# A change to a kernel

A Trainium2 kernel in raw Bass. Each change is traced through the code before it is run; then its result is given, and at the end why.

## The inputs

The reference program's inputs, by name, type and shape:

~~~text
L0_attn_x: float32 [8, 512, 128]
L0_attn_Wq: float32 [128, 128]
L0_attn_bq: float32 [128]
L0_attn_Wk: float32 [128, 128]
L0_attn_bk: float32 [128]
L0_attn_Wv: float32 [128, 128]
L0_attn_bv: float32 [128]
L0_attn_Wo: float32 [128, 128]
L0_attn_bo: float32 [128]
L0_ffn_W1: float32 [8, 128, 512]
L0_ffn_b1: float32 [8, 512]
L0_ffn_W2: float32 [8, 512, 128]
L0_ffn_b2: float32 [8, 128]
L0_ffn_Wr: float32 [128, 8]
L0_ffn_br: float32 [8]
L1_attn_Wq: float32 [128, 128]
L1_attn_Wk: float32 [128, 128]
L1_attn_Wv: float32 [128, 128]
L1_attn_Wo: float32 [128, 128]
L1_ffn_router_w: float32 [16, 128]
L1_ffn_router_b: float32 [16]
L1_ffn_w1: float32 [16, 128, 512]
L1_ffn_b1: float32 [16, 512]
L1_ffn_w2: float32 [16, 512, 128]
L1_ffn_b2: float32 [16, 128]
~~~

## The kernel

This version passes the check below. Parts that the changes do not touch are left out, as marked.

~~~python
from contextlib import ExitStack
import concourse.bass as bass
import numpy as np
from concourse import mybir
ALU = mybir.AluOpType
ACT = mybir.ActivationFunctionType
F32 = mybir.dt.float32
BF16 = mybir.dt.bfloat16
I32 = mybir.dt.int32
U32 = mybir.dt.uint32
AX_X = mybir.AxisListType.X
P = 128
D = 128
BATCHES, SEQ = 8, 512
TOKENS = BATCHES * SEQ
NT = TOKENS // P
GT = SEQ // P
NG = NT // GT
# ... lines 19 to 26 left out
E1, S1 = 16, CAPACITY // P
MAIN, SHORT = 3, S1 - 3
MOE = [dict(E=E0, S=1, tiles=TOKENS * 2 // P + E0 - 1),
       dict(E=E0, S=S0, tiles=TOKENS * 2 // (S0 * P) + E0 - 1)] + [dict(E=E1, S=MAIN, tiles=2 * E1)] * 2
assert CAPACITY == S1 * P and NG * E1 == P
PAIRS = 2 * TOKENS
REGION = 2 * TOKENS
PADDING = float(2 ** 20)
SPARE = MOE[1]["tiles"] * S0 * P - PAIRS
SPARE_AT = E0 * REGION - SPARE
assert SPARE_AT >= (E0 - 1) * REGION + TOKENS + S0 * P and SPARE >= MOE[0]["tiles"] * P - PAIRS
ROW = D + 1
UP, DOWN = FC * P, FC * D
STAY = DOWN + FC + D
WROW = UP + STAY
FFN0, ATTN, FFN1, LINATTN = range(4)
SUBLAYERS = [FFN0, ATTN, FFN0, FFN1, LINATTN, FFN1]
PARTS = 3
PRODUCTS = PARTS * PARTS
QK_ROWS = PRODUCTS * HD
STACK = 96
M_ROW = QK_ROWS
HALF = 64
GROUPS = NG * 4
QK_RING = 4
HI_RING = 3
AHEAD = 2
V_RING = 2
VCOLS = 2 * (HD + 1)
VPAIR = 3 * (HD + 1)
# ... lines 57 to 63 stand in the diff
PAIR = 2
BLOCKS = 20
FRONTS = 4
ROOTS = NG - 2
KNOWN, MET = 4, 5
SOON = 25
UPS = 6
DEEP = 4
LEAD = 4
BEGUN = 6
assert SOON <= -(-(KNOWN * GT * P * 2 - E0 * (P - 1)) // P)
assert BEGUN <= -(-(MET * GT * P * 2 - E0 * (S0 * P - 1)) // (S0 * P))
ARENA = 39740
RING_AT, BEHIND_AT, UPPER_AT, TURNED_AT = 12310, 26754, 28630, 33494
PLACES = [[RING_AT + UPS * UP, RING_AT + UPS * UP + STAY, BEHIND_AT, BEHIND_AT + STAY,
           UPPER_AT + 512, UPPER_AT + 2048, TURNED_AT, TURNED_AT + STAY], list(range(E0))]
assert RING * WROW >= UPS * UP + 2 * STAY
def constant_layout():
    at, out = 0, {}
    for name, n in [("ident", P), ("before", P), ("ones", P), ("tokid", NT), ("eoff", E1),
                    ("region", E1), ("spare", BLOCKS), ("segrow", NG * E0 + 1), ("segplace0", NG * E0), ("segplace1", NG * E0),
                    ("tile", 1), ("tilerow0", 1), ("tilerow1", 1), ("blockmask", D), ("headmask", HEADS),
                    ("rope_c", SEQ), ("rope_s", SEQ)]:
        out[name] = (at, n)
        at += n
# ... lines 89 to 109 left out
        put(f"tilerow{n}", p[:, None] * (MOE[n]["S"] * P))
# ... lines 111 to 119 left out
WEIGHTS = [("r0", E0), ("rb0", GT * E0), ("wq", D), ("wqr", D), ("wk", D), ("wkr", D), ("wv", D), ("wo", D),
           ("lq", D), ("lkv", 2 * D), ("lo", D), ("r1", E1),
# ... lines 122 to 129 left out
def build(nc, x_in, cst_in, w_in, ex0_in, ex1_in, out):
# ... lines 131 to 134 left out
    with ctx:
# ... lines 136 to 148 left out
        XT = sb("XT", [P, 2, SEQ])
        PS = ctx.enter_context(nc.psum_tensor("PS", [P, 8 * 512], F32))
        def bank(n, a=0, b=512):
            return PS[:, 512 * n + a:512 * n + b]
# ... lines 153 to 155 left out
        def wt(name):
            a, n = WL[name]
            return WT[:, a:a + n]
# ... lines 159 to 272 left out
        s_lg, s_lgc = sem("logits_done"), sem("logits_copied")
# ... lines 274 to 276 left out
        s_mask, s_rank = sem("chosen_ready"), sem("ranks_done")
# ... lines 278 to 315 left out
        s_lv, s_kv, s_bd = sem("lin_v_ready"), sem("kv_done"), sem("kv_masked")
        s_ln, s_lao, s_la, s_lat = sem("lin_num_done"), sem("lin_out_ready"), sem("lin_out_t"), sem("lin_at_copied")
        s_lo2, s_lres = sem("lin_wo_done"), sem("lin_residual_done")
        s_l1v, s_l1d, s_l1x = sem("lin_variance_ready"), sem("lin_deviation_ready"), sem("lin_rows_ready")
# ... lines 320 to 324 left out
        s_lmin, s_pl = sem("negative_part_ready"), sem("ranks_read")
# ... lines 326 to 435 left out
        def batch(n):
            return 0 <= n < NG
# ... lines 438 to 450 left out
        def _(sp):
# ... lines 452 to 545 left out
            def moe(L):
                f = ffn_of(L)
                m, T0 = moe_of(f), TILES0[ffn_of(L)]
                S, tiles, ex = m["S"], m["tiles"], ex_in[SUBLAYERS[L] == FFN1]
# ... lines 550 to 618 left out
                else:
                    for b in range(FRONTS, NG):
# ... lines 621 to 655 left out
        def _(pool):
# ... lines 657 to 669 left out
                S, tiles = m["S"], m["tiles"]
# ... lines 671 to 698 left out
                    for n in range(2 if tau < tiles - 4 else 0):
                        if carries(L) and place_of(L, sent // (2 * GT)) <= tau:
                            send_next(sent)
                            sent += 1
                if carries(L):
                    for n in range(sent, 2 * NT):
                        send_next(n)
            def linear(L):
                f = ffn_of(L + 1)
                def deviation_of(b, s_in, s_out, n):
                    a = [LN[:, k, b * GT:b * GT + GT] for k in range(12)]
                    pool.wait_ge(s_in, n)
                    chain(pool.tensor_tensor(a[9], a[6], a[7], ALU.pow))
                    chain(pool.tensor_tensor(a[10], a[9], a[9], ALU.mult))
                    chain(pool.tensor_tensor(a[11], a[10], a[6], ALU.mult))
                    chain(pool.tensor_scalar(a[10], a[11], -0.5, 1.5, ALU.mult, ALU.add))
                    pool.tensor_tensor(a[1], a[9], a[10], ALU.mult).then_inc(s_out, 1)
                def dispatch(r, half):
                    pool.wait_ge(s_row, NG * f + r + 1)
                    pool.wait_ge(s_slot, NG * f + r + 1)
                    for j in range(2 * half, 2 * half + 2):
                        t = r * GT + j
                        for k in range(2):
                            send(L + 1, t, k)
                pool.wait_ge(s_cleared2, 16 * E1)
# ... lines 724 to 731 stand in the diff
                        deviation_of(i, s_l2v, s_l2d, i + 1)
            def attention(L):
                def rotate(b):
                    pool.wait_ge(s_rope, 4 * b + 4)
                    pool.tensor_tensor(QF[:, :, :], QF[:, :, :], QT[:, :, :], ALU.add).then_inc(s_rot, 1)
                    pool.wait_ge(s_hi, b)
                    pool.tensor_tensor(QR[:, :, :], QF[:, :, :], QP[:, 0], ALU.subtract).then_inc(s_r1, 1)
                    pool.wait_ge(s_mid, b)
                    pool.tensor_tensor(QP[:, 2], QR[:, :, :], QP[:, 1], ALU.subtract).then_inc(s_lo, 1)
                pool.wait_ge(s_st1, 1)
                chain(pool.memset(SUM[:, 0], 0.0))
                for b in range(-EARLY // 4, NG + 1):
                    if batch(b - 4):
                        route_send(L + 1, b - 4, 16 * (b - 1) + 6)
                    if batch(b - 2):
                        route_rows(L + 1, b - 2)
                    if batch(b + 1) and b + 1 > 0:
                        rotate(b + 1)
                    if batch(b + 2) and b + 2 > 1:
                        deviations(b + 2)
                route_send(L + 1, NG - 3)
                route_send(L + 1, NG - 2)
                route_tags(L + 1, NG - 1)
                send_rows(L + 1, NG - 1)
# ... lines 756 to 839 left out
        def _(act):
            def open_rows():
                act.wait_ge(s_l1t, 1)
                act.activation(XT[:, 0, :], bank(7), ACT.Copy).then_inc(s_l1c, 1)
# ... lines 844 to 872 left out
            def route(L):
                def turned_rows(b):
# ... lines 875 to 877 left out
                    act.activation(XT[:, b % 2, :], bank(b % 2), ACT.Copy).then_inc(s_fc, 1)
# ... lines 879 to 908 left out
            def moe(L):
                f = ffn_of(L)
                m = moe_of(f)
                S, tiles = m["S"], m["tiles"]
# ... lines 913 to 921 left out
                def carried_rows(b):
                    act.wait_ge(s_ft, NG + b + 1)
                    act.activation(XT[:, b % 2, :], bank(7), ACT.Copy).then_inc(s_fc, 1)
# ... lines 925 to 930 left out
                def first_turned():
                    act.wait_ge(s_tr, 1)
                    act.activation(XT[:, 0, :], bank(7), ACT.Copy).then_inc(s_xt, 1)
# ... lines 934 to 939 left out
                for c in range(begin(L), last_step(L) + 1 if carries(L) else tiles):
# ... lines 941 to 963 left out
                    for b in range(FRONTS):
# ... lines 965 to 977 left out
            def attention(L):
                def front_rows(b):
                    act.wait_ge(s_tr, rows0(L) + b + 1)
                    act.activation(XT[:, 0, :], bank(7), ACT.Copy).then_inc(s_xt, 1)
# ... lines 982 to 988 left out
                def batch_rows(r, n=7):
                    act.wait_ge(s_tr2, r + 1)
                    act.activation(XT[:, 1, :], bank(n), ACT.Copy).then_inc(s_xt2, 1)
                def ranks(r, n=7):
                    act.wait_ge(s_rank, NG * ffn_of(L + 1) + r + 1)
                    act.activation(RKB[:, r % 2, :], bank(n, 0, GT * E0), ACT.Copy).then_inc(s_rk, 1)
                def last_deviation():
                    cols = slice((NG - 1) * GT, NG * GT)
                    act.wait_ge(s_v7, 1)
                    act.activation(LN[:, 8, cols], LN[:, 6, cols], ACT.Sqrt).then_inc(s_d7, 1)
# ... lines 999 to 1013 left out
                def out_rows(b):
                    act.wait_ge(s_ap, b + 1)
                    act.activation(AT[:, :], bank(7), ACT.Copy).then_inc(s_at, 1)
                def step(G, j):
# ... lines 1018 to 1021 left out
                    if j == 0 and g == 2 and batch(b - 1):
                        out_rows(b - 1)
# ... lines 1024 to 1029 left out
                    if j == 1 and G == GROUPS:
                        batch_rows(NG - 2, 0)
                    if j == 3 and g == 2 and batch(b + 2):
                        front_rows(b + 2)
# ... lines 1034 to 1038 left out
                    if j == 2 and g == 1 and batch(b - 2) and b - 2 != NG - 2:
                        batch_rows(b - 2)
# ... lines 1041 to 1049 left out
                out_rows(r)
                last_deviation()
                batch_rows(r)
# ... lines 1053 to 1059 left out
            def linear(L):
# ... lines 1061 to 1074 left out
                def front_centre(b):
                    if b >= FRONTS:
                        act.wait_ge(s_l1t, b - 1)
                        centre(XS[:, b % 2], b, s_l1v, s_l1m, b + 1 - FRONTS)
                def front_scale(b):
                    if b >= FRONTS:
                        scale(XS[:, b % 2], b, s_l1m, s_l1d, s_l1x, b + 1 - FRONTS)
                    elif b >= 2:
                        front_single(b)
                def front_rows(b):
                    act.wait_ge(s_l1t, b + 1)
                    act.wait_ge(s_lk, b)
                    if b == 1:
                        act.wait_ge(s_lq, 1)
                    act.activation(XT[:, 0, :], bank(0), ACT.Copy).then_inc(s_l1c, 1)
# ... lines 1090 to 1106 left out
                def out_rows(b):
                    act.wait_ge(s_la, b + 1)
                    act.activation(LAT[:, b % 2], bank(7), ACT.Copy).then_inc(s_lat, 1)
                def batch_centre(r):
                    centre(XR[:, 0, r * GT:r * GT + GT], r, s_l2v, s_l2m, r + 1)
                def last_root(r):
                    cols = slice(r * GT, r * GT + GT)
                    act.wait_ge(s_l2v, r + 1)
                    act.activation(LN[:, 2, cols], LN[:, 6, cols], ACT.Sqrt).then_inc(s_root, 1)
                def batch_scale(r):
                    if r >= ROOTS:
                        act.wait_ge(s_l2m, r + 1)
                        act.wait_ge(s_end, r + 1 - ROOTS)
                    scale(XR[:, 0, r * GT:r * GT + GT], r, s_l2m, s_l2d, s_l2x, min(r + 1, ROOTS))
                def batch_rows(r):
                    act.wait_ge(s_l2t, r + 1)
                    if r > 0:
                        act.wait_ge(s_lg, NG * f + r)
                    act.activation(XT[:, 1, :], bank(0), ACT.Copy).then_inc(s_l2c, 1)
                def second_rows(r):
                    act.wait_ge(s_l2x, r + 1)
                    act.activation(XR[:, 1, r * GT:r * GT + GT, 0:D], XR[:, 0, r * GT:r * GT + GT, 0:D], ACT.Copy)\
                       .then_inc(s_row, 1)
                def first_exps():
                    act.wait_ge(s_lmin, 1)
                    act.activation(LKE[:, 0], LKM[:, 0], ACT.Exp, scale=-1.0).then_inc(s_lke, 1)
                    act.wait_ge(s_lq, 1)
                    act.activation(LQM[:, 0], bank(1), ACT.Relu, scale=-1.0).then_inc(s_lmin, 1)
                    act.wait_ge(s_lmin, 2)
                    act.activation(LQE[:, 0], LQM[:, 0], ACT.Exp, scale=-1.0).then_inc(s_lqe, 1)
                first_exps()
                front_rows(1)
                for i in range(NG + 1):
                    if batch(i - 1):
                        if i - 1 >= ROOTS:
                            last_root(i - 1)
                        batch_centre(i - 1)
                    if batch(i + 1):
                        negative_parts(i + 1)
                    if batch(i - 1):
                        batch_scale(i - 1)
                    if batch(i + 1):
# ... lines 1149 to 1164 stand in the diff
                elif kind == ATTN:
                    attention(L)
                else:
                    linear(L)
            res = out.rearrange("(t p) d -> p t d", p=P)
            for b in range(NG):
                act.wait_ge(s_comb, NG * (len(FFNS) - 1) + b + 1)
                act.dma_start(res[:, b * GT:b * GT + GT, :], X[:, b * GT:b * GT + GT, :]).then_inc(s_out, 16)
        @block.tensor
        def _(pe):
            pe.wait_ge(s_cst, 16)
            def rank_tokens(out, b, E, n):
                pe.wait_ge(s_mask, n)
                m_ = MB[:, b % 2].rearrange("p a b -> p (a b)")[:, 0:GT * E]
                pe.matmul(out, before_bf[:, :], m_, start=True, stop=False)
                for j in range(GT - 1):
                    pe.matmul(out[:, E * (j + 1):E * GT].rearrange("p (a b) -> p a b", b=E), ones_bf[:, :],
                              m_[:, E * j:E * j + E].unsqueeze(1).to_broadcast((P, GT - 1 - j, E)),
                              start=False, stop=False)
                pe.matmul(out.rearrange("p (a b) -> p a b", b=E), ones_bf[:, :],
                          SUM[:, b, 0:E].unsqueeze(1).to_broadcast((P, GT, E)), start=False, stop=True)\
                  .then_inc(s_rank, 1)
            def count_first(L, out):
                pe.wait_ge(s_known, first_kind(ffn_of(L)) + 1)
                pe.matmul(out.rearrange("p (a b) -> p a b", b=E0), ones_bf[:, :],
                          SUM[:, 1:(MET if L else KNOWN) + 1, 0:E0], start=True, stop=True).then_inc(s_soon_counts, 1)
            def route(L):
                E = E0
                wr = wt("r0")
# ... lines 1194 to 1200 left out
                def logits(b):
                    u = b % 2
                    pe.wait_ge(s_fc, b + 1)
                    if b >= 2:
                        pe.wait_ge(s_lgc, b - 1)
                    for j in range(GT):
                        mm = pe.matmul(bank(2 + u, E * j, E * j + E), XT[:, u, P * j:P * j + P], wr,
                                       start=True, stop=True)
                    mm.then_inc(s_lg, 1)
# ... lines 1210 to 1213 left out
                logits(0)
                ranks(0)
                turn_rows(1)
                logits(1)
                for b in range(1, NG):
                    if b + 1 < NG:
                        turn_rows(b + 1)
                        logits(b + 1)
# ... lines 1222 to 1265 left out
            def moe(L):
                f = ffn_of(L)
                m = moe_of(f)
                E, S, tiles = m["E"], m["S"], m["tiles"]
# ... lines 1270 to 1293 left out
                def carried_logits(b):
                    pe.wait_ge(s_fc, NG + b + 1)
                    if b > 0:
                        pe.wait_ge(s_pl, b)
                    for j in range(GT):
                        mm = pe.matmul(bank(5, E1 * j, E1 * j + E1), XT[:, b % 2, P * j:P * j + P], wt("r1"),
# ... lines 1300 to 1308 left out
                def first_project(n):
# ... lines 1310 to 1313 left out
                    pe.matmul(bank(5 + n % 2 * 2), wt(("wq", "wqr", "wk", "wkr")[n]), XT[:, 0, :], start=True, stop=True)\
                      .then_inc(s_proj, 1)
                def first_values():
                    pe.wait_ge(s_rope, 3)
                    for a in range(GT):
                        mm = pe.matmul(bank(5, P * a, P * a + P), XT[:, 0, P * a:P * a + P], wt("wv"),
# ... lines 1320 to 1326 left out
                def open_keys_values():
                    pe.wait_ge(s_late, f - 1)
                    pe.wait_ge(s_l1c, 1)
                    for j in range(GT):
                        mm = pe.matmul(FIRST_KV[:, j // 2, j % 2], XT[:, 0, P * j:P * j + P], wt("lkv"),
# ... lines 1332 to 1376 left out
            def attention(L):
                def turn_front(b):
                    pe.wait_ge(s_xs, rows0(L) + b + 1)
                    for a in range(GT):
                        mm = pe.transpose(bank(7, P * a, P * a + P), XS[:, b % 2, a, :], ident)
                    mm.then_inc(s_tr, 1)
                def project_front(b, n):
                    if n == 0:
                        pe.wait_ge(s_xt, rows0(L) + b + 1)
                    pe.matmul(bank(7), wt(("wq", "wqr", "wk", "wkr")[n]), XT[:, 0, :], start=True, stop=True)\
                      .then_inc(s_proj, 1)
                def values_front(b):
                    for a in range(GT):
                        mm = pe.matmul(bank(7, P * a, P * a + P), XT[:, 0, P * a:P * a + P], wt("wv"),
# ... lines 1391 to 1429 left out
                def turn_out(b):
                    pe.wait_ge(s_td, 2 * b + 2)
                    for a in range(GT):
                        mm = pe.transpose(bank(7, P * a, P * a + P), AO[:, a, :], ident)
                    mm.then_inc(s_ap, 1)
                def project(b):
                    pe.wait_ge(s_at, b + 1)
                    for a in range(GT):
                        mm = pe.matmul(bank(7, P * a, P * a + P), AT[:, P * a:P * a + P], wt("wo"),
# ... lines 1439 to 1446 left out
                def route_logits(r, n=7):
                    pe.wait_ge(s_xt2, r + 1)
                    for a in range(GT):
                        mm = pe.matmul(bank(n, E0 * a, E0 * a + E0), XT[:, 1, P * a:P * a + P], wt("r0"),
# ... lines 1451 to 1454 left out
                def step(G, j, read):
# ... lines 1456 to 1482 left out
                    if j == 0 and g == 2 and batch(b - 2) and b - 2 != NG - 2:
                        pe.wait_ge(*read)
                        route_logits(b - 2)
                        read = (s_lgc, NG * fr + b - 1)
# ... lines 1487 to 1490 left out
                    if j == 2 and g == 2 and batch(b + 2):
                        pe.wait_ge(*read)
                        turn_front(b + 2)
# ... lines 1494 to 1511 left out
                    if j == 3 and g == 1 and batch(b - 1):
                        pe.wait_ge(*read)
                        turn_out(b - 1)
# ... lines 1515 to 1532 left out
                turn_out(r)
# ... lines 1534 to 1544 left out
                pe.wait_ge(s_lgc, NG * fr + NG)
# ... lines 1546 to 1551 left out
                    tile_outputs(fr, tau - 1)
                tile_outputs(fr, BEGUN - 1)
            def linear(L):
                f = ffn_of(L + 1)
                def turn_front(b):
                    pe.wait_ge(s_l1x, b + 1)
                    if b > 0:
                        pe.wait_ge(s_l1c, b)
                    if b >= 3:
                        pe.wait_ge(s_l2c, b - 2)
                    for j in range(GT):
                        mm = pe.transpose(bank(0, P * j, P * j + P), XS[:, b % 2, j, :], ident)
                    mm.then_inc(s_l1t, 1)
                def queries(b):
                    pe.wait_ge(s_l1c, b + 1)
                    if b > 0:
                        pe.wait_ge(s_lqf, b)
                    pe.matmul(bank(1), wt("lq"), XT[:, 0, :], start=True, stop=True).then_inc(s_lq, 1)
                def keys_values(b):
                    if b > 0:
                        pe.wait_ge(s_lkf, b)
                    for j in range(GT):
                        mm = pe.matmul(PS[:, 1024 + 256 * j:1280 + 256 * j], XT[:, 0, P * j:P * j + P], wt("lkv"),
                                       start=True, stop=True)
                    mm.then_inc(s_lk, 1)
# ... lines 1577 to 1586 stand in the diff
                    mm.then_inc(s_kv, 1)
                def numerators(b):
                    pe.wait_ge(s_bd, b + 1)
                    pe.wait_ge(s_lqf, b + 1)
                    if b > 0:
                        pe.wait_ge(s_lao, b)
                    for j in range(GT):
                        mm = pe.matmul(PS[:, 2560 + 256 * j:2560 + 256 * j + D + HEADS],
                                       LQF[:, b % 2, P * j:P * j + P], BD[:, b % 2, :], start=True, stop=True)
                    mm.then_inc(s_ln, 1)
                def turn_out(b):
                    pe.wait_ge(s_lao, b + 1)
                    if b > 0:
                        pe.wait_ge(s_lres, b)
                    for j in range(GT):
                        mm = pe.transpose(bank(7, P * j, P * j + P), LAO[:, b % 2, j, :], ident)
                    mm.then_inc(s_la, 1)
                def project(b):
                    pe.wait_ge(s_lat, b + 1)
                    for j in range(GT):
                        mm = pe.matmul(bank(7, P * j, P * j + P), LAT[:, b % 2, P * j:P * j + P], wt("lo"),
                                       start=True, stop=True)
                    mm.then_inc(s_lo2, 1)
                def turn_rows(r):
                    pe.wait_ge(s_l2x, r + 1)
                    pe.wait_ge(s_l1c, min(r + 3, NG))
                    for j in range(GT):
                        mm = pe.transpose(bank(0, P * j, P * j + P), XR[:, 0, r * GT + j, 0:D], ident)
# ... lines 1615 to 1626 stand in the diff
                    rank_tokens(bank(4, LRANK, LRANK + GT * E1), r, E1, NG * f + r + 1)
                queries(0)
# ... lines 1629 to 1653 stand in the diff
                elif kind == ATTN:
                    attention(L)
                else:
                    linear(L)
        @block.vector
        def _(dve):
            chain = Chain(dve, s_dve)
            def group_stats(t0):
                for j in range(GT):
                    ins = dve.bn_stats(BST[:, bass.ds(t0 + j, 1), :].rearrange("p a b -> p (a b)"),
                                       X[:, bass.ds(t0 + j, 1), :].rearrange("p a b -> p (a b)"))
                return ins
            def gather(g, b, k):
                if k == 0:
                    dve.wait_ge(s_yin[b % 2], 32 * (NG // 2 * g + b // 2 + 1))
                for j in range(GT):
                    t = b * GT + j
                    ins = dve.scalar_tensor_tensor(out=X[:, t, :], in0=YC[:, b % 2, k, j, :],
                                                   scalar=GATE[:, k, t:t + 1], in1=X[:, t, :],
                                                   op0=ALU.mult, op1=ALU.add)
                if k == 0:
                    chain(ins)
                else:
                    ins.then_inc(s_comb, 1)
                    dve.wait_ge(s_comb, NG * g + b + 1)
# ... lines 1679 to 1695 left out
            def scores_in(b, E, logits, n):
                dve.wait_ge(s_lg, n)
                dve.tensor_tensor(LG[:, :, 0:E], logits.rearrange("p (a b) -> p a b", a=GT),
                                  wt("rb0" if E == E0 else "rb1").rearrange("p (a b) -> p a b", a=GT), ALU.add)\
                   .then_inc(s_lgc, 1)
                dve.wait_ge(s_lgc, n)
                u = b % 2
                chain.many(*[dve.max(out=TOP[:, u, j, :], in_=LG[:, j, 0:E]) for j in range(GT)])
                chain.many(*[dve.max_index(out=WHICH[:, u, j, :], in_max=TOP[:, u, j, :], in_values=LG[:, j, 0:E])
                             for j in range(GT)])
# ... lines 1706 to 1724 left out
            def place(b, E, ranks, n):
                cols = slice(b * GT, b * GT + GT)
                dve.wait_ge(s_rank, n)
                ins = dve.tensor_tensor(WF[:, :, 0:E], ranks.rearrange("p (a b) -> p a b", a=GT),
                                        cst("region")[:, 0:E].unsqueeze(1).to_broadcast((P, GT, E)), ALU.add)
                if E == E1:
                    ins.then_inc(s_pl, 1)
                    dve.wait_ge(s_pl, n - NG * 2)
                else:
                    chain(ins)
                chain(dve.tensor_tensor(PL[:, :, :, 0:E], OH[:, :, :, 0:E],
                                        WF[:, :, 0:E].unsqueeze(1).to_broadcast((P, 2, GT, E)), ALU.mult))
                chain(dve.tensor_reduce(R1[:, 9:11, cols], PL[:, :, :, 0:E], AX_X, ALU.add))
                dve.tensor_copy(SLOT[:, :, cols], R1[:, 9:11, cols]).then_inc(s_slot, 1)
# ... lines 1739 to 1752 left out
            def rope(b, n):
# ... lines 1754 to 1760 left out
                dve.scalar_tensor_tensor(out=to[:, n // 2, :], in0=bank(7 if b else 5 + n % 2 * 2), scalar=wt(bias), in1=turn,
                                         op0=ALU.add, op1=ALU.mult).then_inc(s_rope, 1)
            def values_front(b):
# ... lines 1764 to 1767 left out
                for o in range(2):
                    ins = dve.tensor_tensor(
                        VA[:, t0:t0 + GT, :, :, VCOLS * o:VCOLS * o + HD],
                        bank(7 if b else 5).rearrange("p (t q o j d) -> p t q o j d", t=GT, q=2, o=2, j=4)[:, :, :, o],
                        wt("bv").rearrange("p (q o j d) -> p q o j d", q=2, o=2, j=4)[:, :, o].unsqueeze(1)
# ... lines 1773 to 1836 left out
            def route(L):
# ... lines 1838 to 1848 left out
                dve.tensor_copy(before_bf[:, :], cst("before"))
# ... lines 1850 to 1856 left out
                def scores_of(b):
                    scores_in(b, E, bank(2 + b % 2, 0, GT * E), b + 1)
                scores_of(0)
                for b in range(NG):
# ... lines 1861 to 1873 left out
                    place(b, E, bank(4 + b % 2, 0, GT * E), b + 1)
# ... lines 1875 to 1920 left out
            def moe(L):
                f = ffn_of(L)
                m = moe_of(f)
                E, tiles = m["E"], m["tiles"]
# ... lines 1925 to 1985 left out
                fronts = range(FRONTS if E == E1 else 0)
# ... lines 1987 to 1989 left out
                for c in range(begin(L) + 1, last_step(L) + 1 if carries(L) else tiles + 1):
# ... lines 1991 to 1994 left out
                    for b in fronts:
                        if front_of(b) == c:
                            gather(f, b, 0)
                        if front_of(b) == c - 1 and L + 1 < len(SUBLAYERS):
                            moments(b)
                    if prepares(L):
                        for b in early_starting(L, c):
                            gather(f, b, 0)
                    if carries(L):
                        n = NG * (f + 1) + 1
                        for b in starting(L, c - 4):
                            scores_in(b, E1, bank(5, 0, GT * E1), n + b)
                        for b in starting(L, c):
                            gather(f, b, 0)
# ... lines 2009 to 2012 left out
                    if prepares(L):
                        for b in early_starting(L, c):
                            gather(f, b, 1)
# ... lines 2016 to 2042 left out
                    for b in fronts:
                        if front_of(b) == c:
                            gather(f, b, 1)
                        if front_of(b) == c - 1 and L + 1 < len(SUBLAYERS):
                            inverse_deviation(b)
                    if carries(L):
# ... lines 2049 to 2056 left out
                        for b in starting(L, c):
                            gather(f, b, 1)
                        for b in placing(L, c):
                            place(b, E1, bank(5, 0, GT * E1), n + b)
                if L == len(SUBLAYERS) - 1:
                    for b in range(FRONTS, NG):
                        gather(f, b, 0)
                        gather(f, b, 1)
            def attention(L):
                def combine_front(b, k):
                    gather(ffn_of(L - 1), b, k)
# ... lines 2068 to 2087 left out
                def normalised(q):
                    sums = bank(7).rearrange("p (a j w) -> p a j w", a=GT, j=4)[:, :, :, 0:VCOLS]\
# ... lines 2090 to 2092 left out
                    chain(dve.reciprocal(RD[:, :, :, :], sums[:, :, :, :, HD]))
                    if q % 2 == 0 and q >= 2:
                        dve.wait_ge(s_ap, q // 2)
                    for o in range(2):
                        ins = dve.tensor_tensor(heads[:, :, :, o], sums[:, :, :, o, 0:HD],
                                                RD[:, :, :, o].unsqueeze(3).to_broadcast((P, GT, 4, HD)), ALU.mult)
                    ins.then_inc(s_td, 1)
                def residual(b):
# ... lines 2101 to 2105 left out
                    chain(dve.tensor_tensor(xb, xb, wt("bo").unsqueeze(1).to_broadcast((P, GT, D)), ALU.add))
# ... lines 2107 to 2125 left out
                def choose(r, part, bk=7):
                    n = NG * ffn_of(L + 1) + r + 1
                    if part == 0:
                        scores_in(r, E0, bank(bk, 0, GT * E0), n)
                    if part == 1:
                        if r > 0:
                            dve.wait_ge(s_slot, n - 1)
                        chosen_out(r, E0, n)
                def step(G, j):
# ... lines 2135 to 2144 left out
                    if j == 2 and G == GROUPS:
                        for part in range(2):
                            choose(NG - 2, part, 1)
                    if j == 2 and g == 2 and batch(b - 2) and b - 2 != NG - 2:
                        choose(b - 2, 1)
# ... lines 2150 to 2161 left out
                    if j == 3 and g == 1 and batch(b - 2) and b - 2 != NG - 2:
                        choose(b - 2, 0)
# ... lines 2164 to 2179 left out
                for part in range(2):
                    choose(NG - 1, part)
                add_chosen(NG - 1, E0, n).then_inc(s_sum, 1)
                place(NG - 1, E0, bank(7, 0, GT * E0), n)
# ... lines 2184 to 2191 left out
                        rows_turned(f, tau + 1)
                    outputs_out(f, tau - 1)
                outputs_out(f, BEGUN - 1)
            def linear(L):
                f, E = ffn_of(L + 1), E1
                chain(dve.memset(LV[:, :, :, D:D + 1], 1.0))
                def lin_moments(b, s):
                    t0 = b * GT
                    a = [LN[:, k, t0:t0 + GT] for k in range(12)]
                    chain(group_stats(t0))
                    chain.many(*[dve.bn_aggr(LN[:, 0:10:9, t], BST[:, t, :]) for t in range(t0, t0 + GT)])
                    dve.tensor_scalar(a[8], a[0], -1.0, None, ALU.mult)
                    dve.tensor_scalar(a[6], a[9], LN_EPS, None, ALU.add).then_inc(s, 1)
                def features(b):
                    u = b % 2
                    dve.wait_ge(s_lqe, b + 1)
                    if b >= 2:
                        dve.wait_ge(s_ln, b - 1)
                    dve.scalar_tensor_tensor(out=LQF[:, u], in0=bank(1), scalar=1.0, in1=LQE[:, u],
                                             op0=ALU.add, op1=ALU.max).then_inc(s_lqf, 1)
                    dve.wait_ge(s_lke, b + 1)
                    if b >= 2:
                        dve.wait_ge(s_kv, b - 1)
                    dve.scalar_tensor_tensor(out=LKF[:, u],
                                             in0=PS[:, 1024:2048].rearrange("p (a b) -> p a b", a=GT)[:, :, 0:D],
                                             scalar=1.0, in1=LKE[:, u], op0=ALU.add, op1=ALU.max).then_inc(s_lkf, 1)
                def by_head(b):
                    dve.wait_ge(s_kv, b + 1)
                    dve.tensor_tensor(BD[:, b % 2, 0:D], bank(4, 0, D), cst("blockmask"), ALU.mult)
                    dve.tensor_scalar(BD[:, b % 2, D:D + HEADS], cst("headmask"), bank(4, D, D + 1), None, ALU.mult)\
                       .then_inc(s_bd, 1)
                def divide(b):
                    u = b % 2
                    num = PS[:, 2560:2560 + 256 * GT].rearrange("p (a b) -> p a b", a=GT)
                    dve.wait_ge(s_ln, b + 1)
                    chain(dve.tensor_scalar(LDN[:, u], num[:, :, D:D + HEADS], 1e-6, None, ALU.add))
                    chain(dve.reciprocal(LRD[:, u], LDN[:, u]))
                    dve.tensor_tensor(LAO[:, u].rearrange("p a (h d) -> p a h d", h=HEADS),
                                      num[:, :, 0:D].rearrange("p a (h d) -> p a h d", h=HEADS),
                                      LRD[:, u].unsqueeze(3).to_broadcast((P, GT, HEADS, HD)), ALU.mult)\
                       .then_inc(s_lao, 1)
                def residual(b):
                    xb = X[:, b * GT:b * GT + GT, :]
                    dve.wait_ge(s_lo2, b + 1)
                    dve.tensor_tensor(xb, bank(7).rearrange("p (a b) -> p a b", a=GT), xb, ALU.add)\
                       .then_inc(s_lres, 1)
                    dve.wait_ge(s_lres, b + 1)
                    lin_moments(b, s_l2v)
                def last_deviation(r):
                    a = [LN[:, k, r * GT:r * GT + GT] for k in range(12)]
                    dve.wait_ge(s_root, r + 1 - ROOTS)
                    chain(dve.reciprocal(a[9], a[2]))
                    chain(dve.tensor_tensor(a[10], a[9], a[9], ALU.mult))
                    chain(dve.scalar_tensor_tensor(out=a[11], in0=a[10], scalar=-0.5, in1=a[6],
                                                   op0=ALU.mult, op1=ALU.mult))
                    dve.scalar_tensor_tensor(out=a[1], in0=a[11], scalar=1.5, in1=a[9],
# ... lines 2248 to 2254 stand in the diff
                    else:
                        chain(add_chosen(r, E, n))
                def first_features():
                    dve.wait_ge(s_lke, 1)
                    for h in range(2):
                        ins = dve.scalar_tensor_tensor(out=LKF[:, 0, 2 * h:2 * h + 2], in0=FIRST_KV[:, h, :, 0:D],
                                                       scalar=1.0, in1=LKE[:, 0, 2 * h:2 * h + 2],
                                                       op0=ALU.add, op1=ALU.max)
                    ins.then_inc(s_lkf, 1)
                    dve.wait_ge(s_lqe, 1)
# ... lines 2265 to 2277 stand in the diff
                        features(i + 1)
                    if i == 0:
                        moments(FRONTS - 1)
                        inverse_deviation(FRONTS - 1)
                    if batch(i - 1):
                        choose(i - 1)
                    if batch(i):
# ... lines 2285 to 2290 stand in the diff
                if kind in (FFN0, FFN1):
                    moe(L)
                elif kind == ATTN:
                    attention(L)
                else:
                    linear(L)
CLEARED = 16 * (E1 + SPARE // (S0 * P))
STORES = 16 * 2 * PARTS
LOADS = 16 * 2
BLOCKS32 = P // 32
def kernel(**inputs):
    import concourse.bacc as _bacc
    from concourse import mybir as _mybir
    from concourse.bass_utils import run_bass_kernel_spmd as _run
    a = {k: np.asarray(v) for k, v in inputs.items()}
    turned = (np.arange(D) // HD) * HD + (np.arange(D) + HD // 2) % HD
    def column(v):
        return v.reshape(P, 1)
    def every(v, n=1):
        return np.broadcast_to(np.tile(v.reshape(1, -1), (1, n)), (P, v.size * n))
    by_dim = np.arange(D).reshape(HEADS, HD).T.reshape(-1)
    rotated = turned[by_dim]
    parts = {
        "wq": a["L0_attn_Wq"][by_dim].T, "wqr": a["L0_attn_Wq"][rotated].T,
        "wk": a["L0_attn_Wk"][by_dim].T, "wkr": a["L0_attn_Wk"][rotated].T,
        "wv": a["L0_attn_Wv"].T, "wo": a["L0_attn_Wo"].T,
        "lq": a["L1_attn_Wq"].T, "lkv": np.concatenate([a["L1_attn_Wk"].T, a["L1_attn_Wv"].T], 1),
        "lo": a["L1_attn_Wo"].T, "r0": a["L0_ffn_Wr"], "r1": a["L1_ffn_router_w"].T,
# ... lines 2319 to 2345 left out
~~~

## The check

Each version is built for the chip and then run in the instruction-level simulator with its race detector on. The run must end, and the outputs must be finite and agree with the reference within bounds. A version can fail by a data race, a semaphore race, a deadlock, NaN or inf, wrong values, a read of memory that it has not written, or a refusal by the build. The simulator fills memory that was never written with NaN and refuses most reads of bytes that still belong to an earlier tile. The race detector takes semaphore waits and drains, with what follows from them, as order. Queue order serves between TensorE's matmuls and transposes, except in the row-tile case below; on another engine it does not order a compute instruction's write after an earlier compute instruction's read, whatever the distance. It also counts as data races, when nothing orders them, two engines on one PSUM bank and 32-partition quadrant, reads included; two matmuls from different row tiles of one tiling mode into one bank and quadrant; and two Pool instructions in which different Q7 cores both read or both write the same 16 partitions, the cores being counted from each operand's start partition. A wait on an engine's compute instruction covers its earlier compute instructions. Most reads of SBUF or PSUM bytes last written under another tensor's name are refused, padding included.

## Change 1, to the kernel above

~~~diff
--- before.py
+++ after.py
@@ -57,7 +57,7 @@
 EARLY = 8
 LATE = 16
 XCHUNKS = NG
-LRANK = 192
+LRANK, LLOGIT = 192, 320
 ROUTER = E0 + GT * E0
 RING = 4
 XRING = 8
@@ -724,8 +724,8 @@
                 for i in range(NG + 2):
                     if batch(i - 2):
                         dispatch(i - 2, 0)
-                    if batch(i + 2) and i + 2 >= FRONTS:
-                        deviation_of(i + 2, s_l1v, s_l1d, i + 3 - FRONTS)
+                    if batch(i + 3) and i + 3 >= FRONTS:
+                        deviation_of(i + 3, s_l1v, s_l1d, i + 4 - FRONTS)
                     if batch(i - 2):
                         dispatch(i - 2, 1)
                     if batch(i) and i < ROOTS:
@@ -1149,16 +1149,15 @@
                         exps(i + 1)
                     if batch(i - 1):
                         batch_rows(i - 1)
-                    if batch(i + 2):
-                        front_centre(i + 2)
                     if batch(i):
                         out_rows(i)
-                    if batch(i + 2):
-                        front_scale(i + 2)
                     if batch(i - 1):
                         second_rows(i - 1)
                     if batch(i + 2):
+                        front_scale(i + 2)
                         front_rows(i + 2)
+                    if batch(i + 3):
+                        front_centre(i + 3)
             for L, kind in enumerate(SUBLAYERS):
                 if kind in (FFN0, FFN1):
                     moe(L)
@@ -1577,10 +1576,8 @@
                 def sums(b):
                     pe.wait_ge(s_lkf, b + 1)
                     pe.wait_ge(s_lv, b + 1)
-                    if b == 1:
-                        pe.wait_ge(s_bd, 1)
-                    if b >= 2:
-                        pe.wait_ge(s_lgc, NG * f + b - 1)
+                    if b > 0:
+                        pe.wait_ge(s_bd, b)
                     for j in range(GT):
                         mm = pe.matmul(bank(4, 0, D + 1), LKF[:, b % 2, j, :], LV[:, b % 2, j, :],
                                        start=(j == 0), stop=(j == GT - 1))
@@ -1615,12 +1612,10 @@
                     mm.then_inc(s_l2t, 1)
                 def logits(r):
                     pe.wait_ge(s_l2c, r + 1)
-                    if r + 1 < NG:
-                        pe.wait_ge(s_bd, r + 2)
-                    else:
-                        pe.wait_ge(s_pl, NG + r)
+                    if r > 0:
+                        pe.wait_ge(s_lgc, NG * f + r)
                     for j in range(GT):
-                        mm = pe.matmul(bank(4, E1 * j, E1 * j + E1), XT[:, 1, P * j:P * j + P], wt("r1"),
+                        mm = pe.matmul(bank(4, LLOGIT + E1 * j, LLOGIT + E1 * j + E1), XT[:, 1, P * j:P * j + P], wt("r1"),
                                        start=True, stop=True)
                     mm.then_inc(s_lg, 1)
                 def ranks(r):
@@ -1629,25 +1624,27 @@
                 turn_front(1)
                 sums(0)
                 queries(1)
+                keys_values(1)
                 for i in range(NG + 1):
                     if batch(i):
                         numerators(i)
-                    if i == 0:
-                        keys_values(1)
                     if batch(i - 1):
                         turn_rows(i - 1)
+                    if batch(i):
+                        turn_out(i)
+                    if batch(i - 1):
                         logits(i - 1)
                     if batch(i):
-                        turn_out(i)
                         project(i)
-                    if batch(i + 1):
-                        sums(i + 1)
+                    if batch(i + 2):
+                        turn_front(i + 2)
                     if batch(i - 1):
                         ranks(i - 1)
                     if batch(i + 2):
-                        turn_front(i + 2)
                         queries(i + 2)
                         keys_values(i + 2)
+                    if batch(i + 1):
+                        sums(i + 1)
             for L, kind in enumerate(SUBLAYERS):
                 if kind in (FFN0, FFN1):
                     moe(L)
@@ -2248,7 +2245,7 @@
                                              op0=ALU.add, op1=ALU.mult).then_inc(s_end, 1)
                 def choose(r):
                     n = NG * f + r + 1
-                    scores_in(r, E, bank(4, 0, GT * E), n)
+                    scores_in(r, E, bank(4, LLOGIT, LLOGIT + GT * E), n)
                     chosen_out(r, E, n)
                     if r == NG - 1:
                         add_chosen(r, E, n).then_inc(s_sum1, 1)
@@ -2265,13 +2262,10 @@
                     dve.scalar_tensor_tensor(out=LQF[:, 0], in0=bank(1), scalar=1.0, in1=LQE[:, 0],
                                              op0=ALU.add, op1=ALU.max).then_inc(s_lqf, 1)
                 first_features()
+                by_head(0)
                 for i in range(NG + 1):
-                    if batch(i):
-                        by_head(i)
-                    if batch(i + 2) and i + 2 >= FRONTS:
-                        gather(f - 1, i + 2, 0)
-                        gather(f - 1, i + 2, 1)
-                        lin_moments(i + 2, s_l1v)
+                    if batch(i + 3) and i + 3 >= FRONTS:
+                        lin_moments(i + 3, s_l1v)
                     if batch(i):
                         divide(i)
                     if batch(i + 1):
@@ -2285,6 +2279,11 @@
                         residual(i)
                     if batch(i - 1):
                         place(i - 1, E, bank(4, LRANK, LRANK + GT * E), NG * f + i)
+                    if batch(i + 4) and i + 4 >= FRONTS:
+                        gather(f - 1, i + 4, 0)
+                        gather(f - 1, i + 4, 1)
+                    if batch(i + 1):
+                        by_head(i + 1)
                     if batch(i) and i >= ROOTS:
                         last_deviation(i)
             for L, kind in enumerate(SUBLAYERS):
~~~

### Trace

1. Hunks in order.
- Constants: `LLOGIT = 320` is new, a column offset in bank 4.
- Pool: `deviation_of` moves from i + 2 to i + 3 (`s_l1v`, `s_l1d`, LN).
- ACT: `front_centre` becomes i + 3 at the end of a trip, and `front_scale(i + 2)` moves next to `front_rows` (XS, XT).
- PE `sums`: the waits on `s_bd` 1 and on `s_lgc` are replaced by `s_bd` at b.
- PE `logits`: the waits on `s_bd` r + 2 and `s_pl` are replaced by `s_lgc` at NG*f + r; the output moves to columns 320 up.
- PE loop: `keys_values(1)` goes before the loop, `turn_out` before `logits`, `turn_front` before `ranks`, and `sums(i + 1)` to the end of the trip.
- DVE `choose`: reads logits at LLOGIT.
- DVE loop: `by_head(0)` comes first and `by_head(i + 1)` late; `lin_moments(i + 3)`; gathers i + 4 late.

2. Columns of bank 4. `sums` writes 0 to 128 (`D + 1`). `ranks` writes 192 to 255, as GT*E1 = 64. Logits take 320 to 383. All lie below 512 and are disjoint. Could one group's `start` spoil another? The Trainium skill's PSUM page says a first matmul clears bits, not data, over the whole bank in the written quadrants. The four matmuls of `sums(b)` are issued together, so are those of `rank_tokens`, and each logits matmul is a group of its own. No group is open when another starts, so the sums stay right.

3. Pool, ACT and moments. DVE gathers batch 4 in trip 0, runs `lin_moments(4)` in trip 1; Pool takes `deviation_of(4)` in trip 1 with target 4 + 1 - FRONTS = 1. ACT `front_centre(4)` closes trip 1 with `act.wait_ge(s_l1t, b - 1)`, value 3, meaning `turn_front(2)`, the previous user of XS[:, 0], has read it. `turn_front(2)` is issued in PE trip 0. `front_scale(4)` follows in trip 2. Last: `lin_moments(7)` in trip 4, its gather in trip 3. The counts agree.

4. Bank 0 and XT. PE trip i has `turn_rows(i - 1)`, then `turn_front(i + 2)`. The latter, from batch 3, waits `s_l2c` at b - 2 = i, which is `batch_rows(i - 1)` having emptied bank 0; `turn_rows(i - 1)` waits `s_l1c` at min(i + 2, 8), so `front_rows(i + 1)` has read it. At i = 0 `turn_front(2)` waits `s_l1c` 2. ACT's XT[:, 0] write waits `s_lk` at b. These close.

5. Can the new order deadlock? Trip 1: DVE `divide(1)` needs `numerators(1)`, which needs `s_bd` 2, set by `by_head(1)` at the end of DVE trip 0, fed by `sums(1)` at the end of PE trip 0. `sums(1)` needs `features(1)`, earlier in DVE trip 0. `choose(0)` needs `logits(0)`, which PE issues after `turn_out(1)`; that needs `s_lao` from `divide(1)`, ahead of `choose(0)` on DVE. On ACT `batch_rows(0)` precedes `out_rows(1)`, and PE issues their transposes in the same order. `ranks(0)` follows `turn_front(3)`, whose rows ACT makes without waiting for ranks in the printed lines. No printed cycle appears.

6. `logits(r)` against DVE readers of bank 4. It lost `s_bd` at r + 2. In PE trip i = r + 1 `numerators(i)` comes first and has `pe.wait_ge(s_bd, b + 1)`, value r + 2, so `by_head(r + 1)` has read the sums. That instruction is issued on DVE after `place(r - 1)`, and a wait on a compute instruction covers the engine's earlier compute instructions, so the former ranks have been read too. Scores of r - 1 are covered by `s_lgc`. At r = 7 there is no `numerators(8)`. `turn_rows(7)` waits `s_l2x` 8; printed `batch_scale(7)` waits `s_end` at 2, `last_deviation(7)`, which DVE issues after `place(6)` in trip 7. So the removed `s_pl` is replaced by this chain, as long as `scale` increments its last argument after those waits; its body is left out.

7. `ranks(r)` against readers: it waits `s_mask`, raised for the choice of r, which follows the scores read of r. `by_head(r + 1)` is covered by step 6. Good.

8. `sums` against readers. PE trip i now ends:
`ranks(i - 1)`, `queries(i + 2)`, `keys_values(i + 2)`, `sums(i + 1)`.
Take i = 1: `ranks(0)` raises `s_rank`; DVE then runs `place(0, ...)`, whose first instruction reads `bank(4, LRANK, ...)` on all partitions. `sums(2)` then writes `bank(4, 0, D + 1)`. Does anything make `sums(2)` wait until that read is over?

9. Its waits, one at a time.
- `pe.wait_ge(s_bd, b)`, b = 2: `by_head(1)`. That is DVE trip 0, before `place(0)`, which is in trip 1. It does not cover it.
- `pe.wait_ge(s_lkf, b + 1)`, 3: `features(2)`, in DVE trip 1 but ahead of `choose(0)`, `residual(1)` and `place(0)`. Not covered.
- `pe.wait_ge(s_lv, b + 1)`, 3: the writer of LV's values is left out, but DVE's whole trip is printed and has no separate call for it.
- `queries(3)`: `s_l1c` 4 and `s_lqf` 3; the second is `features(2)` again. `front_rows(3)` on ACT waits `s_l1t` 4 and `s_lk` 3, both from PE before or at trip 1.
- `keys_values(3)`: `s_lkf` 3.

10. Could ACT carry the order through an omitted body? ACT trip 1 runs `negative_parts(2)` and `exps(2)` before anything else of batch 2; `features(2)` waits on their result and stands ahead of `place(0)` on DVE, so those calls cannot wait for `place(0)` without deadlock. `out_rows(1)` waits `s_la`, before `residual(1)`, itself ahead of `place(0)`. `second_rows(0)` waits `s_l2x`. `front_single(3)`, left out, concerns front rows prepared earlier; no printed line ties it to `s_pl`. At i = 2 `front_scale(4)` waits `s_l1d`, from moments in DVE trip 1, one trip before `place(1)`. So the middle trips have no cover either.

11. Before the change `sums(i + 1)` stood ahead of `ranks(i - 1)`, so the rank read was not pending when the sums were written; the next bank 4 write then waited for `by_head(i + 1)`, then issued on DVE after `place(i - 1)`. Moving `sums` behind `ranks` took that away. For i = 1 to 6 the pair stands unordered. The Trainium skill's PSUM page says a TensorE write and a VectorE access in one bank and quadrant collide even at disjoint columns, and that the hardware does not arbitrate.

12. Weighing. Space, legality, slot counts and progress give no fault in the printed lines. The rank read of `place(i - 1)` on DVE beside the `sums(i + 1)` write on PE, both in bank 4, has no semaphore between them. The data itself sits in different columns, so values could well come out right in the simulator; the detector is expected to report the bank conflict first, at trip 1 of the linear layer. Only an omitted wait, such as one inside `front_single`, could alter this for an early trip, and hardly for the later ones. The forecast is a data race.

Verdict before the run: it fails with a data race (chance of passing: 7 in 100).

### Result

The version failed with a data race.

~~~text
PsumBankConflict: PSUM bank conflict (core 0): DVE READ(PS) and the earlier PE WRITE(PS) both use PSUM bank 4, partitions 0-31, and nothing orders them: the earlier instruction is PE instruction #3875 and engine DVE is only synchronized with PE instructions through #3866.
Prior Instruction I-22227 :  PE Matmult out=[dt.float32@PS_set+2048:[[4096, 128], [1, 129]]] in=[dt.float32@arena_set+33285:[[39740, 128], [1, 129]], dt.float32@arena_set+32258:[[39740, 128], [1, 128]]] start_tensor_calc=False stop_tensor_calc=True tile_size=(128, 128) tile_position=(0, 0)  update:S[kv_done]++1
Current Instruction I-28368 : DVE TensorTensor wait:S[ranks_done]>=25 out=[dt.float32@arena_set+192:[[39740, 128], [1, 64]]] in=[dt.float32@PS_set+2240:[[4096, 128], [1, 64]], dt.float32@CST_set+432:[[1832, 128], [0, 4], [1, 16]]] op=AluOpType.add  update:S[ranks_read]++1
~~~

## Trying a fix

Steps 8 to 11 found it. PE #3875, raising `kv_done`, is the last matmul of `sums(2)`; the DVE read is `place(0)`: `ranks_done` 25 is 8*3+1, PS_set+2240 is bank 4, column 192. `sums(b)` needs `s_pl` at NG+b-1.

~~~diff
--- before.py
+++ after.py
@@ -1579,4 +1579,6 @@
                     if b > 0:
                         pe.wait_ge(s_bd, b)
+                    if b >= 2:
+                        pe.wait_ge(s_pl, NG + b - 1)
                     for j in range(GT):
                         mm = pe.matmul(bank(4, 0, D + 1), LKF[:, b % 2, j, :], LV[:, b % 2, j, :],
~~~

`place(r)` raises `s_pl` to NG+r+1, so `sums(b)` now starts after `place(b - 2)` has read bank 4, for b = 2 to 7. That place needs `ranks(b - 2)`, issued ahead of `sums(b)`, and precedes `by_head(b)` on DVE, so no cycle appears. `keys_values` ahead of `sums` loses its `s_lv` cover, but `s_l1c` likely replaces it. The remaining risk is a second race in left-out bodies. Chance of passing: 86 in 100.

The patched version passed the check.

The run confirms that the added `s_pl` wait orders the rank read of `place(b - 2)` before `sums(b)` for b = 2 to 7, and that no second fault was hidden; the patched version was not run on a chip. The patch cures the fault. It gives up only the overlap of `sums(b)` with that read and the DVE work ahead of it. The forecast's `s_l1c` cover for `keys_values` rests on left-out lines, as it says.

## Why change 1 failed

The deciding rule is the one that the Trainium skill's PSUM page gives and the message enforces: a TensorE write and a VectorE access in one bank and quadrant can collide, even at disjoint columns, when nothing orders them. Before the change `sums(i + 1)` was issued ahead of `ranks(i - 1)`, so the wait of `place(i - 1)` on `s_rank` covered that write too. A chip that overlaps the two raises `PSUM_COLLISION` and may read wrong ranks.

The trace in hindsight. The forecast was right. Steps 8 and 9 decided it, with the trip-1 order on PE and the waits of `sums(2)` whose source is printed; step 11 gives the rule and the lost protection.

One detail of step 6 is wrong: the last argument of `scale` is a count, and the semaphore meant, `s_l2x`, is the argument before it.

Step 6 rested on the left-out body of `scale`, step 9 on the unseen writer of LV, step 10 on `front_single`. The failing run settles the last two for trip 1: neither orders the pair. It stopped at the first conflict, so it did not show the same pair in trips 2 to 6, where the printed lines have the same gap; the patch covers those trips too. The patched version passed with no `s_pl` wait in `logits(7)`, which agrees with the chain of step 6.

To carry over. When matmuls on a shared PSUM bank are reordered, take each VectorE or ScalarE access to that bank and quadrant, even at other columns, and check that waits order every TensorE write there before or after it, directly or through a chain. For a read whose engine has no wait, on the read or before it, that reaches the next TensorE write, that write needs a wait that follows from the read's completion.
